# A change to a kernel

A Trainium2 kernel in raw Bass. Each change is traced through the code before it is run; then its result is given, and at the end why.

## The inputs

From the reference program:

~~~python
kernel_name = 'mk_decoder_postln_d1_seqx_r8_197fe4'
~~~

The reference program's inputs, by name, type and shape:

~~~text
x: float32 [16, 56, 256]
ctx_1024: float32 [16, 1500, 128]
L0_attn_Wq: float32 [16, 256, 16]
L0_attn_bq: float32 [16, 16]
L0_attn_Wk: float32 [16, 256, 16]
L0_attn_bk: float32 [16, 16]
L0_attn_Wv: float32 [16, 256, 16]
L0_attn_bv: float32 [16, 16]
L0_attn_Wo: float32 [256, 256]
L0_attn_bo: float32 [256]
L0_xattn_Wq: float32 [256, 2048]
L0_xattn_Wk: float32 [128, 2048]
L0_xattn_Wv: float32 [128, 2048]
L0_xattn_Wo: float32 [2048, 256]
L0_xattn_gq: float32 [128]
L0_xattn_gk: float32 [128]
L0_ffn_proj1: float32 [1024, 256]
L0_ffn_proj1_bias: float32 [1024]
L0_ffn_proj2: float32 [256, 1024]
L0_ffn_proj2_bias: float32 [256]
L0_ffn_gate_w: float32 [256, 8]
~~~

## The kernel

This version passes the check below. Parts that the changes do not touch are left out, as marked.

~~~python
import concourse.bass as bass
from concourse import mybir
from contextlib import ExitStack
F32 = mybir.dt.float32
F32R = mybir.dt.float32r
ALU = mybir.AluOpType
ACT = mybir.ActivationFunctionType
AX = mybir.AxisListType
B, T, E = 16, 56, 256
C, SK = 128, 1500
NH, HD = 16, 16
XH, XD = 16, 128
FF = 1024
P = 128
TOK = B * T
NT = TOK // P
EC = E // P
KT = 12
KP = SK // KT
UH = 8
UW = UH * T
# ... lines 22 to 39 left out
def self_attention(nc, outer, a, ident, gains, x_nat, xT, yT, x1T_hi, x1T_lo, qo, wk_parts, xq_lo, vo_stored):
    ctx = ExitStack()
    with ctx:
        def sb(name, shape, dt=F32):
            return ctx.enter_context(nc.sbuf_tensor(name, shape, dt))
        def sem(name):
            return outer.enter_context(nc.semaphore(name))
        PAIRS = B // 2
# ... lines 48 to 55 left out
        parity = sb("sa_parity", [P, 2])
        qT = sb("sa_qT", [P, EC, TOK + 8])
        kT2 = sb("sa_kT2", [P, EC, 2, TOK])
        vbd = sb("sa_vbd", [P, B, NH // 2, 2 * HD])
# ... lines 60 to 77 left out
        WQ_PART = EC * XH * XD // PAIRS
        FIRST_QUARTER = (0, 4)
# ... lines 80 to 102 left out
        GROUPS = (0, 4), (4, NT)
        def sync(sp):
            for n in range(2):
                cols = slice(n * UW, (n + 1) * UW)
# ... lines 107 to 123 left out
        def gpsimd(pool):
# ... lines 125 to 127 left out
            def shift(p):
                pr = probs[:, p % NP, :, 0:T]
                pool.wait_ge(max_ready, p + 1)
                pool.tensor_tensor(pr, pr, rmax[:, p % NP, :].unsqueeze(2).broadcast_to([P, NH, T]),
                                   ALU.subtract).then_inc(shifted, 1)
# ... lines 133 to 143 left out
            for p in range(PAIRS):
# ... lines 145 to 148 left out
                if p in LO_AT:
                    i = LO_AT.index(p)
                    part = slice(FIRST_QUARTER[i] * WQ_PART, (FIRST_QUARTER[i] + 1) * WQ_PART)
                    pool.wait_ge(xq_hi_ready, i + 1)
                    pool.tensor_tensor(xq_lo[:, part], xwq[:, part], xq_hi[:, part].bitcast(F32), ALU.subtract
                                       ).then_inc(xq_lo_ready, 1)
        def scalar(act):
            act.dma_start(wq[:, :, :], a.sa_wq.rearrange("(k p) n -> p k n", p=P)).then_inc(q_loaded, 16)
            act.dma_start(bias[:, :, :], a.sa_bias).then_inc(bias_loaded, 16)
            act.dma_start(parity[:, :], a.parity).then_inc(bias_loaded, 16)
# ... lines 159 to 168 left out
            def take_v(m):
# ... lines 170 to 172 left out
                act.activation(vbd[0:T, 4 * m:4 * m + 4, :, 0:HD],
                               ps[0:T, m, :].rearrange("p (b g d) -> p b g d", b=4, d=HD),
                               ACT.Copy).then_inc(v_low, 1)
# ... lines 176 to 179 left out
            def take_pT(p):
# ... lines 181 to 183 left out
                act.activation(pT[:, p % 2, :, :], ps[:, 0:2, :].rearrange("p k (g q) -> p (k g) q", q=P),
                               ACT.Copy).then_inc(pT_ready, 1)
# ... lines 186 to 190 left out
            def take_vo(m):
                act.wait_ge(vo_mm, m + 1)
                act.activation(vo[:, m * 2 * E:(m + 1) * 2 * E], ps[:, VO_BANK, :], ACT.Copy).then_inc(vo_ready, 1)
            def table(g):
                tiles = slice(*GROUPS[g])
                act.wait_ge(ln_table, g + 1)
                act.activation(lnl[:, tiles], lna[:, tiles], ACT.Ln).then_inc(ln_log, 1)
                act.wait_ge(ln_log, g + 1)
                act.activation(lny[:, tiles], lnl[:, tiles], ACT.Exp, scale=-0.5).then_inc(ln_est, 1)
            def x1T_high(n):
                act.wait_ge(x1T_mm, n + 1)
                act.activation(x1T_hi[:, :, n * P:(n + 1) * P],
                               ps[:, X1_BANKS[n], 0:EC * P].rearrange("p (k t) -> p k t", k=EC),
                               ACT.Copy).then_inc(hi_ready, 1)
# ... lines 205 to 208 left out
            for p in range(PAIRS):
# ... lines 210 to 214 left out
                if p in HI_AT:
                    if p == HI_AT[0]:
                        act.wait_ge(xwq_loaded, 16)
                    quarter = FIRST_QUARTER[HI_AT.index(p)]
                    part = slice(quarter * WQ_PART, (quarter + 1) * WQ_PART)
                    act.activation(xq_hi[:, part], xwq[:, part], ACT.Copy).then_inc(xq_hi_ready, 1)
# ... lines 221 to 226 left out
        def scalar_late(act):
            for n in range(*GROUPS[1]):
                act.wait_ge(x1T_mm, n + 1)
                act.activation(x1T_hi[:, :, n * P:(n + 1) * P],
                               ps[:, X1_BANKS[n], 0:EC * P].rearrange("p (k t) -> p k t", k=EC),
                               ACT.Copy).then_inc(hi_ready, 1)
        def x1T_low(dve, n):
            dve.wait_ge(hi_ready, n + 1)
            dve.tensor_tensor(x1T_lo[:, :, n * P:(n + 1) * P],
                              ps[:, X1_BANKS[n], 0:EC * P].rearrange("p (k t) -> p k t", k=EC),
                              x1T_hi[:, :, n * P:(n + 1) * P].bitcast(F32), ALU.subtract).then_inc(lo_ready, 1)
        def vector(dve):
# ... lines 239 to 241 left out
            for m in range(4):
                i, n = divmod(m, 2)
                dve.wait_ge(kT_mm, m + 1)
                for par in range(2):
                    dve.tensor_scalar(kT2[:, i, par, n * UW:(n + 1) * UW], ps[:, 4 + m, 0:UW],
                                      bias[:, 1, i:i + 1], parity[:, par:par + 1],
# ... lines 248 to 282 left out
            def variances(g):
                tiles = slice(*GROUPS[g])
                dve.wait_ge(stat_ready, tiles.stop)
                dve.tensor_scalar(lna[:, tiles], mv[:, tiles, 1], LN_EPS, None, ALU.add).then_inc(ln_table, 1)
            def normalise(g):
                tiles = slice(*GROUPS[g])
                dve.wait_ge(ln_table, g + 1)
                dve.wait_ge(ln_est, g + 1)
                link(rsqrt_refine(dve, link, lny[:, tiles], lna[:, tiles], lnt[:, tiles]))
                for n in range(*GROUPS[g]):
                    dve.tensor_scalar(z[:, n, :], z[:, n, :], mv[:, n, 0:1], lny[:, n:n + 1],
                                      ALU.subtract, ALU.mult).then_inc(x1_ready, 1)
# ... lines 295 to 329 left out
        def tensor(pe):
            pe.wait_ge(warm_set, 1)
            for _ in range(WARM):
# ... lines 333 to 357 left out
            def scores(p):
# ... lines 359 to 364 left out
                for e in range(2):
                    b = 2 * p + e
                    for i in range(EC):
                        for r in range(4):
                            rows = slice(32 * r, 32 * r + 32)
# ... lines 370 to 444 left out
def query_path(nc, outer, a, ident, gains, x1T_hi, x1T_lo, qo, wk_parts, xq_lo, wk_in, ctxT_in, wk_loaded, ctxT_loaded,
               x_nat, vo_stored, attention):
    ctx = ExitStack()
    with ctx:
        def sb(name, shape, dt=F32):
            return ctx.enter_context(nc.sbuf_tensor(name, shape, dt))
        def sem(name):
            return outer.enter_context(nc.semaphore(name))
# ... lines 453 to 457 left out
        WQ_PART = QH * XD
        PART_AT = {1: 1, 4: 5, 8: 2, 11: 6, 15: 3, 18: 7}
# ... lines 460 to 506 left out
        def tensor(pe):
            def project(v):
# ... lines 509 to 517 left out
                out, rows, cols = ps[:, v % 4, :], slice(n * P, (n + 1) * P), slice(quarter * 512, (quarter + 1) * 512)
# ... lines 519 to 549 left out
        def gpsimd(pool):
# ... lines 551 to 554 left out
            for v in range(V):
# ... lines 556 to 563 left out
                pool.tensor_tensor(rt[:, i, :], c15[:, :].broadcast_to([P, QH]), rt[:, i, :], ALU.subtract).then_inc(newton, 1)
                pool.wait_ge(newton, 4 * v + 4)
                pool.tensor_tensor(rs[:, i, :], rs[:, i, :], rt[:, i, :], ALU.mult).then_inc(rs_ready, 1)
                if v in PART_AT:
                    part = slice(PART_AT[v] * WQ_PART, (PART_AT[v] + 1) * WQ_PART)
                    pool.wait_ge(wq_hi_ready, sum(u <= v for u in PART_AT))
                    pool.tensor_tensor(xq_lo[:, part], xwq[:, part], xq_hi[:, part].bitcast(F32), ALU.subtract
                                       ).then_inc(wq_lo_ready, 1)
        def scalar(act, beside):
            act.wait_ge(gains_ready, 1)
            act.wait_ge(c15_set, 2)
            for v in range(LAST):
# ... lines 576 to 582 left out
                if TURN_LAG <= v < V + TURN_LAG:
# ... lines 584 to 588 left out
                    act.activation(qhT[:, quarter % 2, :, n * P:(n + 1) * P],
                                   ps[:, 4 + w % 2, :].rearrange("p (g t) -> p g t", g=QH),
                                   ACT.Copy, scale=gqk[:, 0:1]).then_inc(qhT_ready, 1)
# ... lines 592 to 599 left out
                if v in PART_AT:
                    part = slice(PART_AT[v] * WQ_PART, (PART_AT[v] + 1) * WQ_PART)
                    act.activation(xq_hi[:, part], xwq[:, part], ACT.Copy).then_inc(wq_hi_ready, 1)
                for m in products_at(v):
                    if m == 0:
                        act.wait_ge(vo_stored, 32)
                    if m % 2 == 0:
                        act.wait_ge(qp_mm, m + 1)
                        act.activation(q_prime(m), ps[:, 6, 0:UW], ACT.Copy).then_inc(qp_taken[0], 1)
# ... lines 609 to 641 left out
class Phase:
# ... lines 643 to 646 left out
    def at(self, per_phase, const):
        if self.pair is None:
            return per_phase * self.b + const
        return self.pair * (2 * per_phase) + (per_phase * self.i + const)
    def parity(self):
        return (self.i if self.b is None else self.b) % 2
    def within(self, first, last):
        return self.b is None or first <= self.b <= last
    def tokens(self):
        start = self.at(T, 0)
        return slice(start, start + T) if self.pair is None else bass.ds(start, T)
def each_phase(body):
    for b in range(-1, B + 1):
        body(Phase(b))
def wait(eng, s, value):
    if not isinstance(value, int) or value > 0:
        eng.wait_ge(s, value)
STEPS = 2 * KT
SHIFT_LAG = KT + 2
EXP_LAG = SHIFT_LAG + 1
# ... lines 667 to 678 stand in the diff
QW = UW // QC
MAX_TURN, MAX_SPREAD = 1, 2
LAST_SHIFTS = {2: (-12, -10), 3: (-8, -6), 4: (-4, -2)}
EARLY_STATS = (B - 1, 16, 0), (B - 1, 18, 1), (B, 4, 2), (B, 5, 3), (B, 18, 4), (B, 18, 5)
def pos_s(ph, j):
    h, t = divmod(j, KT)
    if ph.b is not None:
        u = 2 * ph.b + h
        return KT * u + t + (u - 2 + (t > TD) if u >= 2 else 0)
    return ph.at(2 * (KT + 1), (KT + 1) * h + t - 2 + (t > TD))
def pos_d(ph, h):
    if ph.b is not None:
        u = 2 * ph.b + h
        return min(KT * u + TD + 1, STEPS * B) + u - 2
    return ph.at(2 * (KT + 1), (KT + 1) * h + TD - 1)
def bank_s(ph, j):
    h, t = divmod(j, KT)
    return pos_s(ph, j) % 2 if ph.b is not None else (h + t + (t > TD)) % 2
def bank_d(ph, h):
    return pos_d(ph, h) % 2 if ph.b is not None else (h + TD + 1) % 2
def closes(ph, j):
    return j % KT == (TD_LAST if ph.b == B and j >= KT else TD) and (
        ph.b is None or 2 <= 2 * ph.b + j // KT <= 2 * B + 1)
def splits_den(ph, j):
    return j >= 0 and ph.b != B and j % KT == TD - 2 and closes(ph, j + 2)
def lagged(ph, j, lag):
    y = j - lag
    return y if ph.b is None or 0 <= STEPS * ph.b + y < STEPS * B else None
def ended_half(ph, h):
    return ph.b is None or 1 <= 2 * ph.b + h <= 2 * B
def lagged_pair(ph, j, lag):
    y = lagged(ph, j, lag)
    return y if y is not None and y % 2 == 0 else None
# ... lines 712 to 719 stand in the diff
    last = ph.b + y // STEPS == B - 1 and y // KT % 2
# ... lines 721 to 729 stand in the diff
SPLIT_PAIRS = KT // 2 - 1
def pairs_split(ph, y):
    return ph.at(2 * SPLIT_PAIRS, SPLIT_PAIRS * (y // KT) + y % KT // 2)
# ... lines 733 to 739 stand in the diff
    return [divmod(i, XH) for i in range(first, last)]
def vector_heads(ph):
    return UH if ph.b == -1 else WH
def split_at(ph, j):
    if j % 4 or not ph.within(-1, 14):
        return None
    if j == 20:
        return (2, 0) if ph.within(-1, 13) else None
    return (1, j // 4 + 1)
def cross_attention(nc, a, qo, wk_parts, ctxT_in, ctxT_lo, probs, probs_r, wk_in, wk_loaded, ctxT_loaded, vo, vo_loaded,
                    mlp, attention, query):
    ctx = ExitStack()
    with ctx:
        def sb(name, shape, dt=F32):
            return ctx.enter_context(nc.sbuf_tensor(name, shape, dt))
        def sem(name):
            return ctx.enter_context(nc.semaphore(name))
        wk_hi, wk_lo = wk_parts[:, 0, :], wk_parts[:, 1, :]
        ctxT_hi = sb("xa_ctxT_hi", [P, 2, KT, KP], F32R)
        nat_r = overlay(nc, "xa_nat_r", [KP, 2, KT, C], F32R)
        ctx_nat = sb("xa_ctx_nat", [KP, 2, KT, C])
        nat_hi = sb("xa_nat_hi", [KP, len(SPLIT_TILES), C], F32R)
# ... lines 762 to 764 left out
        scores = sb("xa_scores", [P, SC, UH, T])
# ... lines 766 to 773 left out
        ss = sb("xa_ss", [KP, KT, XH])
        lg = sb("xa_lg", [KP, KT // 2, XH])
        nt = lg
        rk = sb("xa_rk", [KP, 2, KT, XH])
        ones = sb("xa_ones", [KP, 1])
        ones_r = sb("xa_ones_r", [KP, 1], F32R)
        c15 = sb("xa_c15", [KP, 1])
        ident = sb("xa_ident", [P, P], F32R)
        ident_in = probs[:, NPR - 1, 0:P]
        qmax = sb("xa_qmax", [QW, QC], F32R)
        k_ps = ctx.enter_context(nc.psum_tensor("xa_k_ps", [P, 3, 512], F32))
        max_ps = ctx.enter_context(nc.psum_tensor("xa_max_ps", [P, 512], F32))
        s_ps = ctx.enter_context(nc.psum_tensor("xa_s_ps", [P, 2, 512], F32))
        o_ps = ctx.enter_context(nc.psum_tensor("xa_o_ps", [P, 2, 512], F32))
        def score_slot(ph, j):
            return scores[0:KP, ph.at(STEPS, j) % SC, :, :].rearrange("p h q -> p (h q)")
        def score_pair(ph, y):
            slot = ph.at(STEPS, y) % SC
            return scores[0:KP, slot:slot + 2, :, :].rearrange("p s h q -> p s (h q)")
        def gmax_pair(y):
            return gmax[:, (y // KT) % 2, :].unsqueeze(1).broadcast_to([KP, 2, UW])
# ... lines 795 to 805 stand in the diff
            if ph.b == -1:
                return scores[0:KP, KT + 4 * (j % 2):KT + 4 * (j % 2) + 3, :, :].rearrange("p s h q -> p (s h q)")[:, 0:UH * XD]
            return sq[:, j % 2, :]
        wk_hi_ready, wk_lo_ready, ones_set = (
            sem("xa_wk_hi_ready"), sem("xa_wk_lo_ready"), sem("xa_ones_set"))
        nat_loaded = [sem(f"xa_nat_loaded{i}") for i in range(2)]
        part_loaded = [[sem(f"xa_part_loaded{i}_{c}") for c in range(KT // 4)] for i in range(2)]
        hi_ready, lo_ready = sem("xa_hi_ready"), sem("xa_lo_ready")
        qhi_ready, qlo_ready = sem("xa_qhi_ready"), sem("xa_qlo_ready")
        k_done, squared, summed = sem("xa_k_done"), sem("xa_squared"), sem("xa_summed")
        mean_ready, ln_ready, table_ready, rk_ready = (
            sem("xa_mean_ready"), sem("xa_ln_ready"), sem("xa_table_ready"), sem("xa_rk_ready"))
        den_ln, den_table, den_step = (
            sem("xa_den_ln"), sem("xa_den_table"), sem("xa_den_step"))
        nat_hi_ready, nat_lo_ready, p_hi_ready, p_lo_ready = (
            sem("xa_nat_hi_ready"), sem("xa_nat_lo_ready"), sem("xa_p_hi_ready"), sem("xa_p_lo_ready"))
        newton, eps_set = sem("xa_newton"), sem("xa_eps_set")
        den_hi_ready, den_lo_ready, ones_r_set = sem("xa_den_hi_ready"), sem("xa_den_lo_ready"), sem("xa_ones_r_set")
        s_done, s_taken = sem("xa_s_done"), sem("xa_s_taken")
        max_done, gmax_ready = sem("xa_max_done"), sem("xa_gmax_ready")
        ident_loaded, ident_ready = sem("xa_ident_loaded"), sem("xa_ident_ready")
        max_turned, qmax_ready, max_spread = sem("xa_max_turned"), sem("xa_qmax_ready"), sem("xa_max_spread")
        vector_shifted, pool_shifted, exp_done, den_done, pv_done = (
# ... lines 829 to 834 left out
        def _(sp):
            def load_part(ph, c):
# ... lines 837 to 839 left out
                sp.dma_start(ctxT_in[:, to.parity(), 2 * c:2 * c + 2, :].rearrange("c t p -> c (t p)"),
                             src[:, 2 * c * KP:(2 * c + 2) * KP]).then_inc(part_loaded[to.parity()][c // 2], 16)
            def load_nat(ph):
                src = a.ctx[ph.b].rearrange("(p t) c -> p (t c)", t=KT) if ph.b is not None else \
                    a.ctx[bass.ds(ph.at(1, 0), 1)].rearrange("o (p t) c -> (o p) (t c)", t=KT)
                sp.dma_start(ctx_nat[:, ph.parity(), :, :].rearrange("p t c -> p (t c)"), src
                             ).then_inc(nat_loaded[ph.parity()], 16)
            def body(ph):
# ... lines 848 to 852 left out
                if ph.within(-1, 14):
                    wait(sp, pv_done, ph.at(STEPS, 0))
# ... lines 855 to 858 left out
                if ph.b == B - 1:
                    sp.wait_ge(k_done, 2 * STEPS * B)
                    sp.dma_start(vo[:, :, :], a.vo).then_inc(vo_loaded, 16)
                    sp.wait_ge(summed, STEPS * B)
                    mlp.load_x1(sp)
                if ph.b == B:
                    sp.wait_ge(s_done, pos_s(Phase(B - 1), STEPS - 1) + 1)
                    sp.wait_ge(max_turned, 2 * B)
                    mlp.load_first(sp)
                    sp.wait_ge(exp_done, STEPS * (B - 1) + 18)
                    sp.wait_ge(p_hi_ready, SPLIT_PAIRS * (2 * B - 1) + 2)
# ... lines 870 to 880 left out
        def _(pool):
            def q_low(ph, h):
                pool.wait_ge(qhi_ready, ph.at(2, h + 1))
                pool.tensor_tensor(q_lo[:, h, :, :], qo[:, UH * h:UH * h + UH, ph.tokens()],
                                   q_hi[:, h, :, :].bitcast(F32), ALU.subtract).then_inc(qlo_ready, 1)
            def split_low(ph, c):
                i = ph.parity()
                pool.wait_ge(hi_ready, ph.at(KT // 2, c + 1))
                pool.tensor_tensor(ctxT_lo[:, i, 2 * c:2 * c + 2, :], ctxT_in[:, i, 2 * c:2 * c + 2, :],
                                   ctxT_hi[:, i, 2 * c:2 * c + 2, :].bitcast(F32), ALU.subtract).then_inc(lo_ready, 1)
            def refine_rk(ph, ahead, g):
                n = 3 if ahead else 2
                rk_g = rk[:, ph.shift(ahead).parity(), g, :]
# ... lines 894 to 898 left out
                pool.tensor_tensor(nt[:, :, :], c15[:, :].unsqueeze(2).broadcast_to([KP, KT // 2, XH]), nt[:, :, :],
                                   ALU.subtract).then_inc(newton, 1)
# ... lines 901 to 908 left out
            def body(ph):
                if ph.b == -1:
                    q_low(Phase(0), 0)
                for j in range(STEPS):
# ... lines 913 to 915 left out
                    if splits_den(ph, j - 1):
                        pool.wait_ge(den_hi_ready, ph.at(2, h - 1))
                        pool.tensor_tensor(den_lo[:, :], den[:, :], den_hi[:, :].bitcast(F32), ALU.subtract
# ... lines 919 to 922 left out
                    for step, ahead, g in ((13, 1, slice(0, 6)), (1, 0, slice(6, 12))):
# ... lines 924 to 926 left out
                    if y is not None and not vector_shifts(y) and not (ph.b == B and y >= -KT):
                        if y % KT == 2 * VS:
                            pool.wait_ge(gmax_ready, ph.at(2, y // KT + 1))
                            pool.wait_ge(max_done, ph.at(2 * (KT - 1), (KT - 1) * (y // KT + 1)))
                        pool.tensor_tensor(score_pair(ph, y), score_pair(ph, y), gmax_pair(y), ALU.subtract
                                           ).then_inc(pool_shifted, 1)
                    y = lagged_pair(ph, j, DEN_LAG)
                    if y is not None and y % KT:
                        wait(pool, exp_done, ph.at(STEPS, y + 2))
                        if y % KT == 2:
                            wait(pool, den_done, ph.at(2 * ADDS, ADDS * (y // KT)))
                            so_far = probs_pair(y - 2)
                        else:
                            wait(pool, den_done, ph.at(2 * ADDS, ADDS * (y // KT) + y % KT // 2 - 1))
                            so_far = den2[:, :, :]
                        pool.tensor_tensor(den2[:, :, :], probs_pair(y), so_far, ALU.add).then_inc(den_done, 1)
                    y = lagged_pair(ph, j, FOLD_LAG)
                    if y is not None and y % KT == KT - 2:
                        before = Phase(ph.b, ph.pair, ph.i) if h else ph.shift(-1)
                        if before.b is None or 2 * before.b + 1 - h >= 2:
                            wait(pool, s_done, pos_d(before, 1 - h) + 1)
                        wait(pool, den_done, ph.at(2 * ADDS, ADDS * (y // KT + 1) - 1))
                        pool.tensor_tensor(den[:, :], den2[:, 0, :], den2[:, 1, :], ALU.add).then_inc(den_done, 1)
                    y = lagged_pair(ph, j, LOW_LAG)
# ... lines 951 to 957 stand in the diff
                                           ).then_inc(p_lo_ready, 1)
                    if ph.within(0, 15):
# ... lines 960 to 966 stand in the diff
            mlp.gpsimd_tail(pool, pv_done)
        @block.scalar
        def _(act):
            def q_high(ph, h):
                act.activation(q_hi[:, h, :, :], qo[:, UH * h:UH * h + UH, ph.tokens()], ACT.Copy
                               ).then_inc(qhi_ready, 1)
            def split_high(ph, c):
                i = ph.parity()
                if ph.within(0, 1) and ph.b is not None:
                    act.wait_ge(ctxT_loaded[i], 16)
                else:
                    act.wait_ge(part_loaded[i][c // 2], 32 * (ph.b // 2) if ph.b is not None else
                                ph.pair * 32 + 32 * (ph.i // 2))
                if ph.within(2, B):
                    act.wait_ge(s_done, pos_s(ph.shift(-2), KT + 2 * c + 1) + 1)
                act.activation(ctxT_hi[:, i, 2 * c:2 * c + 2, :], ctxT_in[:, i, 2 * c:2 * c + 2, :],
                               ACT.Copy).then_inc(hi_ready, 1)
            def body(ph):
                for j in range(STEPS):
                    h, t = divmod(j, KT)
# ... lines 987 to 989 left out
                    if ph.within(-1, 14):
                        wait(act, k_done, ph.at(2 * STEPS, 2 * STEPS + 2 * j + 1))
                        wait(act, summed, ph.at(STEPS, STEPS + j - 1))
                        act.activation(squares(ph, j)[:, 0:4 * XD], k_ps[0:KP, (2 * j) % 3, :], ACT.Square
                                       ).then_inc(squared, 1)
                    if t == MAX_SPREAD and ended_half(ph, h):
                        act.wait_ge(max_spread, ph.at(2, h))
                        wait(act, pool_shifted, ph.at(2 * GS, GS * (h - 2)))
                        act.activation(gmax[:, 1 - h, :], o_ps[0:KP, 1 - h, 0:UW], ACT.Copy).then_inc(gmax_ready, 1)
                    if closes(ph, j):
                        n = ph.at(2, h - 1)
                        act.wait_ge(s_done, pos_d(ph, h) + 1)
                        wait(act, o_taken, ph.at(2, h - 2))
                        act.activation(rden[:, :], s_ps[:, bank_d(ph, h), 0:UW], ACT.Ln).then_inc(den_ln, 1)
                        act.wait_ge(den_ln, n)
                        act.activation(rden[:, :], rden[:, :], ACT.Exp, scale=-1.0).then_inc(den_table, 1)
                    y = lagged_pair(ph, j, EXP_LAG)
                    if y is not None:
                        if vector_shifts(y) or ph.b == B and y >= -KT:
                            act.wait_ge(vector_shifted, vector_shifts_done(ph, y))
                        else:
                            act.wait_ge(pool_shifted, pool_shifts_done(ph, y))
                        wait(act, pv_done, ph.at(STEPS, y - NPR + 2))
# ... lines 1013 to 1019 stand in the diff
                            act.activation(p_hi[:, y // 2 % (NPR // 2), 1, :], score_slot(ph, y + 1), ACT.Exp
                                           ).then_inc(p_hi_ready, 1)
# ... lines 1022 to 1029 stand in the diff
                        for g in range(own, 4):
                            head = UH * (j % 2) + 4 + g
                            cols = k_ps[0:KP, (2 * j + 1) % 3, g * XD:(g + 1) * XD]
                            act.activation(cols, cols, ACT.Square, accum_out=ss[:, j // 2, head:head + 1])
                        act.activation(squares(ph, j)[:, 4 * XD:(4 + own) * XD],
                                       k_ps[0:KP, (2 * j + 1) % 3, 0:own * XD], ACT.Square).then_inc(squared, 1)
                    if splits_den(ph, j):
                        act.wait_ge(den_done, ph.at(2 * ADDS, ADDS * (h - 1)))
                        act.activation(den_hi[:, :], den[:, :], ACT.Copy).then_inc(den_hi_ready, 1)
                    for step, ahead, g in ((13, 1, slice(0, 6)), (1, 0, slice(6, 12))):
                        if j == step and ph.shift(ahead).within(0, 15):
                            n = ph.at(2, 3 if ahead else 2)
                            act.wait_ge(mean_ready, n)
                            act.activation(lg[:, :, :], ss[:, g, :], ACT.Ln, scale=1.0 / HALF).then_inc(ln_ready, 1)
                            act.wait_ge(ln_ready, n)
                            act.activation(rk[:, ph.shift(ahead).parity(), g, :], lg[:, :, :], ACT.Exp, scale=-0.5
                                           ).then_inc(table_ready, 1)
                    if t == 4 and ph.within(0, 15) and not (ph.b == 15 and h == 1):
                        if h == 1:
                            act.wait_ge(s_done, pos_s(ph, KT - 1) + 1)
                        elif ph.b != 0:
                            act.wait_ge(s_done, pos_s(ph.shift(-1), STEPS - 1) + 1)
                        q_high(ph.shift(h), 1 - h)
                    if ph.b == B and j == 6:
                        mlp.table(act, 0, 0, 1)
            def beside(c):
                if 0 <= c < 4:
                    if c == 0:
                        act.wait_ge(wk_loaded, 16)
                    part = slice(c * 512, (c + 1) * 512)
                    act.activation(wk_hi[:, part], wk_in[:, part], ACT.Copy).then_inc(wk_hi_ready, 1)
# ... lines 1061 to 1065 left out
            act.activation(ident[:, :], ident_in, ACT.Copy).then_inc(ident_ready, 1)
            act.wait_ge(ones_set, 2)
            act.activation(ones_r[:, :], ones[:, :], ACT.Copy).then_inc(ones_r_set, 1)
            act.wait_ge(query.x1_stored, 16)
            act.wait_ge(query.qp_mm, query.products)
            act.wait_ge(query.qp_taken[1], query.products // 2)
            q_high(Phase(0), 0)
            each_phase(body)
            mlp.scalar_tail(act)
        @block.vector
        def _(dve):
            link = linker(dve, mlp.dve_chain)
            def body(ph):
                for j in range(STEPS):
                    h, t = divmod(j, KT)
                    if ph.b == 0 and j == 0:
                        dve.wait_ge(mlp.whi_stored, 32)
                        dve.wait_ge(mlp.wlo_stored, 32)
                    if ph.within(0, 15):
                        wait(dve, s_done, pos_s(ph, j) + 1)
                        if j in (0, 6):
                            dve.wait_ge(rk_ready, ph.at(2, 1 + j // 6))
                        raw = s_ps[0:KP, bank_s(ph, j), 0:UW].rearrange("p (g q) -> p g q", q=T)
                        key_scale = rk[:, ph.parity(), t, UH * h:UH * h + UH].unsqueeze(2).broadcast_to([KP, UH, T])
                        if t == 0:
                            wait(dve, max_done, ph.at(2 * (KT - 1), (KT - 1) * h))
                            dve.tensor_tensor(max_ps[0:KP, 0:UW].rearrange("p (g q) -> p g q", q=T), raw, key_scale,
                                              ALU.mult)
                        wait(dve, exp_done, ph.at(STEPS, j - SC + 1))
                        dve.tensor_tensor(scores[0:KP, ph.at(STEPS, j) % SC, :, :], raw, key_scale, ALU.mult
                                          ).then_inc(s_taken, 1)
                    if t == MAX_TURN and ended_half(ph, h):
                        dve.wait_ge(max_turned, ph.at(2, h))
                        dve.tensor_reduce(qmax[:, :],
                                          o_ps[0:QW, 1 - h, 0:QC * KP].rearrange("p (c k) -> p c k", c=QC),
                                          AX.X, ALU.max).then_inc(qmax_ready, 1)
                    if (ph.within(-1, 14) and j >= 1) or (ph.within(0, 15) and j == 0):
                        i = (j - 1) % STEPS
                        of = ph if j >= 1 else ph.shift(-1)
                        dve.wait_ge(squared, ph.at(2 * STEPS, 2 * STEPS + 2 * j))
                        dve.tensor_reduce(ss[:, i // 2, UH * (i % 2):UH * (i % 2) + vector_heads(of)],
                                          squares(of, i).rearrange("p (g d) -> p g d", d=XD), AX.X, ALU.add
                                          ).then_inc(summed, 1)
                    if ph.within(0, 15) and t >= 1:
                        dve.wait_ge(s_taken, pos_s(ph, j) + 1)
                        wait(dve, max_done, ph.at(2 * (KT - 1), (KT - 1) * h + t - 1))
                        if t == KT - 1:
                            wait(dve, max_turned, ph.at(2, h))
                        dve.tensor_tensor(cmax[0:KP, :] if t == KT - 1 else max_ps[0:KP, 0:UW], score_slot(ph, j),
                                          max_ps[0:KP, 0:UW], ALU.max).then_inc(max_done, 1)
                    for step, ahead, g in ((13, 1, slice(0, 6)), (1, 0, slice(6, 12))):
                        if not ph.shift(ahead).within(0, 15):
                            continue
                        n = 3 if ahead else 2
                        if j == step:
                            dve.wait_ge(summed, ph.at(STEPS, STEPS + KT if ahead else STEPS))
# ... lines 1122 to 1125 left out
                    pairs = [KT * (h - 1) + VECTOR_SHIFTS[t]] if t in VECTOR_SHIFTS and ended_half(ph, h) else []
                    if ph.b == B:
                        pairs = list(LAST_SHIFTS.get(j, ()))
                    for y in pairs:
                        if y % KT == 0:
                            dve.wait_ge(gmax_ready, ph.at(2, y // KT + 1))
                        dve.tensor_tensor(score_pair(ph, y), score_pair(ph, y), spread_pair(y), ALU.subtract
# ... lines 1133 to 1136 left out
                    if ph.b == B and j == 5:
                        mlp.variances(dve, 0, 0, 1)
                    if ph.b == B and j == 9:
                        mlp.normalise(dve, link, 0, 0, 1)
                    if closes(ph, j):
# ... lines 1142 to 1145 left out
                        dve.scalar_tensor_tensor(rden[:, :], rd, 2.0, rden[:, :], ALU.subtract, ALU.mult
                                                 ).then_inc(s_taken, 1)
                        dve.wait_ge(s_taken, pos_d(ph, h) + 1)
                        dve.wait_ge(pv_done, ph.at(STEPS, KT * (h - 1)))
                        dve.scalar_tensor_tensor(qo[:, UH * h:UH * h + UH, ph.shift(-1).tokens()],
                                                 o_ps[:, h, 0:UW].rearrange("p (g q) -> p g q", q=T), -1.0,
                                                 rden[:, :].rearrange("p (g q) -> p g q", q=T), ALU.mult, ALU.mult
                                                 ).then_inc(o_taken, 1)
            def beside(c):
                if 1 <= c <= 4:
                    part = slice((c - 1) * 512, c * 512)
                    dve.wait_ge(wk_hi_ready, c)
                    dve.tensor_tensor(wk_lo[:, part], wk_in[:, part], wk_hi[:, part].bitcast(F32), ALU.subtract
# ... lines 1159 to 1168 left out
        def _(pe):
            def three(out, l_hi, l_lo, r_hi, r_lo, first=True, last=True):
                pe.matmul(out, l_hi, r_hi, start=first, stop=False)
                pe.matmul(out, l_hi, r_lo, start=False, stop=False)
                return pe.matmul(out, l_lo, r_hi, start=False, stop=last)
            def project_k(ph, j, c):
                if ph.b == -1 and j < 2:
                    pe.wait_ge(wk_lo_ready, 2 * j + c + 1)
                i, t, cols = ph.shift(1).parity(), j // 2, slice((2 * (j % 2) + c) * 512, (2 * (j % 2) + c + 1) * 512)
                return three(k_ps[0:KP, (2 * j + c) % 3, :], ctxT_hi[:, i, t, :], ctxT_lo[:, i, t, :],
                             wk_hi[:, cols], wk_lo[:, cols])
            def turn_max(ph, h):
                wait(pe, max_done, ph.at(2 * (KT - 1), (KT - 1) * h))
                wait(pe, o_taken, ph.at(2, h - 2))
                for c in range(QC):
                    mm = pe.transpose(o_ps[0:QW, 1 - h, c * KP:(c + 1) * KP],
                                      cmax[0:KP, c * QW:(c + 1) * QW], ident[0:KP, 0:KP].bitcast(F32))
                mm.then_inc(max_turned, 1)
            def spread_max(ph, h):
                pe.wait_ge(qmax_ready, ph.at(2, h))
                for c in range(QC):
                    mm = pe.matmul(o_ps[0:KP, 1 - h, c * QW:(c + 1) * QW],
# ... lines 1191 to 1193 left out
            def body(ph):
                for j in range(STEPS):
                    h, t = divmod(j, KT)
                    if ph.within(-1, 14):
# ... lines 1198 to 1200 left out
                        wait(pe, squared, ph.at(2 * STEPS, 2 * STEPS + 2 * j - 2))
                        project_k(ph, j, 0).then_inc(k_done, 1)
                    if ph.within(0, 15):
# ... lines 1204 to 1206 left out
                        wait(pe, s_taken, pos_s(ph, j) - 1)
                        i = ph.parity()
                        three(s_ps[0:KP, bank_s(ph, j), 0:UW], ctxT_hi[:, i, t, :], ctxT_lo[:, i, t, :],
                              q_hi[:, h, :, :].rearrange("p g q -> p (g q)"),
                              q_lo[:, h, :, :].rearrange("p g q -> p (g q)")).then_inc(s_done, 1)
                    if closes(ph, j):
                        out = s_ps[:, bank_d(ph, h), 0:UW]
                        wait(pe, s_taken, pos_d(ph, h) - 1)
                        if ph.b == B:
# ... lines 1216 to 1221 left out
                            pe.wait_ge(den_lo_ready, ph.at(2, h - 1))
                            pe.matmul(out, ones_r[:, 0:1].broadcast_to([KP, P]), den_lo[:, :],
                                      start=False, stop=True).then_inc(s_done, 1)
                    if ph.b == 0 and j == KT:
                        pe.wait_ge(ones_set, 2)
                        pe.wait_ge(ident_ready, 1)
                        pe.wait_ge(ones_r_set, 1)
                    if t == MAX_TURN and ended_half(ph, h):
                        turn_max(ph, h)
                    if t == MAX_SPREAD and ended_half(ph, h):
                        spread_max(ph, h)
                    if ph.within(-1, 14):
                        wait(pe, squared, ph.at(2 * STEPS, 2 * STEPS + 2 * j - 1))
                        project_k(ph, j, 1).then_inc(k_done, 1)
                    y = lagged(ph, j, PV_LAG)
                    if y is not None:
                        ty, hy, of = y % KT, (y // KT) % 2, ph.shift(y // STEPS)
                        if ty == 0:
                            pe.wait_ge(vector_shifted, vector_shifts_done(ph, y + KT - 2))
                            pe.wait_ge(gmax_ready, ph.at(2, y // KT + 1))
# ... lines 1242 to 1253 stand in the diff
                            wait(pe, exp_done, ph.at(STEPS, y + 1))
                            pe.matmul(o_ps[:, hy, 0:UW], ctx_nat[:, of.parity(), ty, :], probs[0:KP, y % NPR, :],
                                      start=(ty == 0), stop=False).then_inc(pv_done, 1)
                    for n, head in early_products(ph, j):
                        if n == 0 and head == 0:
                            pe.wait_ge(vo_loaded, 16)
                            pe.wait_ge(squared, 2 * STEPS * B)
                        mm = pe.matmul(mlp.early_bank(n), qo[:, head, n * P:(n + 1) * P], vo[:, head, :],
                                       start=(head == 0), stop=(head == XH - 1))
                        if head == XH - 1:
                            mm.then_inc(mlp.z_mm, 1)
            attention.tensor(pe)
            query.tensor(pe)
            each_phase(body)
            mlp.tensor_tail(pe, o_taken)
class Arrays:
    pass
def overlay_after(nc, space, name, shape, dt=F32):
    with nc.sbuf_tensor(name + "_space", [P, space // 4], F32):
        return overlay(nc, name, shape, dt)
class OutputAndMlp:
    FC = FF // P
    NHB = 4
    GROUPS = ((0, 4), (4, 7)), ((0, 4), (4, 6), (6, 7))
# ... lines 1278 to 1283 left out
    def __init__(self, nc, ctx, a, qo, vo):
        def sem(name):
            return ctx.enter_context(nc.semaphore(name))
# ... lines 1287 to 1291 left out
        p_hi_at = ctx_nat_at + 4 * (2 * KT + len(SPLIT_TILES)) * C
        q_hi_at = p_hi_at + 4 * NPR * UW
        scores_at = q_hi_at + 4 * 2 * 2 * UW
        sq_at = scores_at + 4 * SC * UW
# ... lines 1296 to 1318 left out
        self.wraw = [overlay_after(nc, at, f"ws_raw{i}", [P, EC * FF]) for i, at in enumerate((scores_at, p_hi_at))]
        self.wlo = [overlay_after(nc, at, f"ws_lo{i}", [P, EC * FF], F32R) for i, at in enumerate((scores_at, p_hi_at))]
        self.whi = overlay_after(nc, scores_at + 4 * UW * 5, "ws_hi", [P, EC * FF], F32R)
        with nc.psum_tensor("om_ps", [P, 8, 512], F32) as ps:
# ... lines 1323 to 1367 left out
    def split_weights(self, pool, m):
        i, c = divmod(m, 4)
        part = slice(512 * c, 512 * (c + 1))
# ... lines 1371 to 1374 left out
        pool.tensor_copy(self.whi[:, part], self.wraw[i][:, part]).then_inc(self.whi_made, 1)
        pool.wait_ge(self.whi_made, m + 1)
        pool.tensor_tensor(self.wlo[i][:, part], self.wraw[i][:, part], self.whi[:, part].bitcast(F32), ALU.subtract
# ... lines 1378 to 1383 left out
    def gpsimd_tail(self, pool, pv_done):
        pool.wait_ge(pv_done, STEPS * B)
# ... lines 1386 to 1389 left out
    def table(self, act, i, g, count):
        tiles = slice(*self.GROUPS[i][g])
        act.wait_ge(self.ln_a, count)
        act.activation(self.lnl[:, i, tiles], self.lna[:, i, tiles], ACT.Ln).then_inc(self.ln_l, 1)
        act.wait_ge(self.ln_l, count)
        act.activation(self.lny[:, i, tiles], self.lnl[:, i, tiles], ACT.Exp, scale=-0.5).then_inc(self.ln_y, 1)
    def x2T_high(self, act, n):
        act.wait_ge(self.x2T_mm, n + 1)
        act.activation(self.x2T_hi[:, :, n * P:(n + 1) * P],
                       self.ps[:, self.TURN_BANKS[n], 0:EC * P].rearrange("p (k t) -> p k t", k=EC),
                       ACT.Copy).then_inc(self.x2T_hi_ready, 1)
    def scalar_tail(self, act):
# ... lines 1402 to 1406 left out
        for m in range(2 * FC):
# ... lines 1408 to 1419 left out
            act.activation(self.hT_hi[:, f, n * UW:(n + 1) * UW], h_in[:, m % NHB, :], ACT.Copy
# ... lines 1421 to 1434 left out
    def variances(self, dve, i, g, count):
        tiles = slice(*self.GROUPS[i][g])
        dve.wait_ge(self.stat_ready, NT * i + tiles.stop)
        dve.tensor_scalar(self.lna[:, i, tiles], self.mv[:, tiles, 1], LN_EPS, None, ALU.add).then_inc(self.ln_a, 1)
    def normalise(self, dve, link, i, g, count):
        tiles, z, lny = slice(*self.GROUPS[i][g]), self.z, self.lny
        dve.wait_ge(self.ln_a, count)
        dve.wait_ge(self.ln_y, count)
        link(rsqrt_refine(dve, link, lny[:, i, tiles], self.lna[:, i, tiles], self.lnt[:, i, tiles]))
        for n in range(*self.GROUPS[i][g]):
            dve.tensor_scalar(z[:, n, :], z[:, n, :], self.mv[:, n, 0:1], lny[:, i, n:n + 1],
                              ALU.subtract, ALU.mult).then_inc(self.out_ready if i else self.x2_ready, 1)
    def x2T_low(self, dve, n):
        dve.wait_ge(self.x2T_hi_ready, n + 1)
        dve.tensor_tensor(self.x2T_lo[:, :, n * P:(n + 1) * P],
                          self.ps[:, self.TURN_BANKS[n], 0:EC * P].rearrange("p (k t) -> p k t", k=EC),
                          self.x2T_hi[:, :, n * P:(n + 1) * P].bitcast(F32), ALU.subtract).then_inc(self.x2T_lo_ready, 1)
    def vector_tail(self, dve, link):
# ... lines 1453 to 1458 left out
        for m in range(2 * FC):
# ... lines 1460 to 1468 left out
            dve.tensor_tensor(self.hT_lo[:, f, n * UW:(n + 1) * UW], h_in[:, m % NHB, :],
                              hT_hi[:, f, n * UW:(n + 1) * UW].bitcast(F32), ALU.subtract).then_inc(self.h_lo_ready, 1)
# ... lines 1471 to 1478 left out
    def tensor_tail(self, pe, o_taken):
        FC, ps, ident = self.FC, self.ps, self.ident
        def three(out, l_hi, l_lo, r_hi, r_lo, first, last):
            pe.matmul(out, l_hi, r_hi, start=first, stop=False)
            pe.matmul(out, l_hi, r_lo, start=False, stop=False)
            return pe.matmul(out, l_lo, r_hi, start=False, stop=last)
        def project_last(first, last):
            for h in range(first, last):
# ... lines 1487 to 1495 left out
        def up(n):
            pe.wait_ge(self.x2T_lo_ready, self.HALF_TILES[n])
            for f in range(FC):
# ... lines 1499 to 1504 left out
                for k in range(EC):
                    cols = slice(n * UW, (n + 1) * UW)
                    mm = three(ps[:, self.UP_BANKS[m % 4], 0:UW], self.w1_hi[:, k, f * P:(f + 1) * P],
# ... lines 1508 to 1510 left out
        pe.wait_ge(o_taken, 2 * B - 1)
# ... lines 1512 to 1515 left out
        pe.wait_ge(o_taken, 2 * B)
# ... lines 1517 to 1521 left out
        for n in range(NT):
# ... lines 1523 to 1527 left out
            rows = slice(n * P, (n + 1) * P)
            for f in range(FC):
                mm = three(ps[:, self.DOWN_BANKS[n % 4], 0:E], self.hT_hi[:, f, rows], self.hT_lo[:, f, rows],
                           self.w2_hi[:, f, :], self.w2_lo[:, f, :], f == 0, f == FC - 1)
            mm.then_inc(self.y_mm, 1)
def program(nc, a):
    with ExitStack() as outer:
        vo_loaded = outer.enter_context(nc.semaphore("vo_loaded"))
        with ExitStack() as ctx:
# ... lines 1537 to 1539 left out
            ctx.enter_context(nc.sbuf_tensor("qo_space", [P, XH * TOK], F32))
# ... lines 1541 to 1562 left out
def kernel(**inputs):
# ... lines 1564 to 1575 left out
    host = {
# ... lines 1577 to 1579 left out
        "ctxT": ctx.reshape(B, KP, KT, C).transpose(0, 3, 2, 1).reshape(B, C, SK),
# ... lines 1581 to 1591 left out
        "parity": np.stack([(rows // HD + 1) % 2, rows // HD % 2], axis=1).astype(np.float32),
# ... lines 1593 to 1605 left out
    return r.results[0]["out"].reshape(B, T, E)
~~~

## The check

Each version is built for the chip and then run in the instruction-level simulator with its race detector on. The run must end, and the outputs must be finite and agree with the reference within bounds. A version can fail by a data race, a semaphore race, a deadlock, NaN or inf, wrong values, a read of memory that it has not written, or a refusal by the build. The simulator fills memory that was never written with NaN and refuses most reads of bytes that still belong to an earlier tile.

## Change 1, to the kernel above

~~~diff
--- before.py
+++ after.py
@@ -667,12 +667,13 @@
 DEN_LAG = EXP_LAG + 2
 FOLD_LAG = DEN_LAG + 1
 ADDS = KT // 2
-PV_LAG = EXP_LAG + 5
+PV_LAG = EXP_LAG + 6
 LOW_LAG = EXP_LAG + 3
-TD = 8
+TD = 9
 TD_LAST = 6
 NPR = 8
 EARLY = 6
+EARLY_STEPS = 18
 WH = 6
 QC = 4
 HALF = 0.5 * XD ** -0.5
@@ -712,8 +713,8 @@
 def adds_done(ph, y):
     half, k = y // KT, y % KT // 2
     return ph.at(2 * ADDS, ADDS * half + max(k, 1))
-VECTOR_SHIFTS = {2: 0, 4: 2, 6: 4, 7: 6}
-VS, GS = 4, 2
+VECTOR_SHIFTS = {2: 0, 3: 2, 5: 4, 7: 6, 8: 8}
+VS, GS = 5, 1
 def vector_shifts(y):
     return y % KT < 2 * VS
 def vector_shifts_done(ph, y):
@@ -721,9 +722,20 @@
     return ph.at(2 * VS, VS * (y // KT) + (y % KT // 2 + 1 if last else min(y % KT // 2 + 1, VS)))
 def pool_shifts_done(ph, y):
     return ph.at(2 * GS, GS * (y // KT) + y % KT // 2 + 1 - VS)
-PAIR_SPLITS = (0, 2, 1, 1, 2, 2)
+PAIR_SPLITS = (0, 2, 2, 2, 2, 2)
 SPLIT_TILES = [2 * i + o for i, n in enumerate(PAIR_SPLITS) for o in range(2 - n, 2)]
-NAT_PARTS = ((2, 4), (5, 6), (7, 12))
+LAST_SPLITS = (0, 1, 1, 1, 1, 1)
+NAT_PARTS = slice(2, 4), slice(4, 6), slice(6, 12)
+LAST_PARTS = slice(3, 6, 2), slice(7, 8), slice(9, 12, 2)
+NAT_ENDS = 4, 6, KT
+def tiles_of(part):
+    return list(range(KT))[part]
+def split_tiles(ph, y):
+    return (LAST_SPLITS if ph.b + y // STEPS == B - 1 else PAIR_SPLITS)[y % KT // 2]
+def nat_parts(ph):
+    return LAST_PARTS if ph.b == B - 1 else NAT_PARTS
+def nat_place(ph, tile):
+    return [t for part in nat_parts(ph) for t in tiles_of(part)].index(tile)
 NAT_HI_AT = {17: (0, 1), 21: (2,)}
 NAT_LO_AT = {18: (0, 1), 23: (2,)}
 SC = 20
@@ -733,7 +745,7 @@
 def early_products(ph, j):
     if ph.b == B - 1 and j >= 4:
         first, last = 3 * (j - 4), 3 * (j - 3)
-    elif ph.b == B and j < STEPS - TD + 2:
+    elif ph.b == B and j < EARLY_STEPS:
         first, last = 3 * (STEPS - 4) + 2 * j, 3 * (STEPS - 4) + 2 * (j + 1)
     else:
         return []
@@ -795,11 +807,11 @@
         def spread_pair(y):
             return o_ps[0:KP, (y // KT) % 2, 0:UW].unsqueeze(1).broadcast_to([KP, 2, UW])
         def nat_part(nat, ph, part):
-            return nat[:, ph.parity(), slice(*NAT_PARTS[part]), :]
-        def nat_hi_part(part):
-            first, last = NAT_PARTS[part]
-            at = SPLIT_TILES.index(first)
-            return nat_hi[:, at:at + last - first, :]
+            return nat[:, ph.parity(), nat_parts(ph)[part], :]
+        def nat_hi_part(ph, part):
+            tiles = tiles_of(nat_parts(ph)[part])
+            at = nat_place(ph, tiles[0])
+            return nat_hi[:, at:at + len(tiles), :]
         def probs_pair(y):
             return probs[0:KP, y % NPR:y % NPR + 2, :]
         def squares(ph, j):
@@ -951,7 +963,7 @@
                     if y is not None and y % KT:
                         pool.wait_ge(p_hi_ready, pairs_split(ph, y))
                         pool.wait_ge(den_done, adds_done(ph, y))
-                        first = 2 - PAIR_SPLITS[y % KT // 2]
+                        first = 2 - split_tiles(ph, y)
                         slots = slice(y % NPR + first, y % NPR + 2)
                         pool.tensor_tensor(probs_r[0:KP, slots, :], probs[0:KP, slots, :],
                                            p_hi[:, y // 2 % (NPR // 2), first:2, :].bitcast(F32), ALU.subtract
@@ -960,7 +972,7 @@
                         for part in NAT_LO_AT.get(j, ()):
                             pool.wait_ge(nat_hi_ready, ph.at(len(NAT_PARTS), part + 1))
                             pool.tensor_tensor(nat_part(nat_r, ph, part), nat_part(ctx_nat, ph, part),
-                                               nat_hi_part(part).bitcast(F32), ALU.subtract).then_inc(nat_lo_ready, 1)
+                                               nat_hi_part(ph, part).bitcast(F32), ALU.subtract).then_inc(nat_lo_ready, 1)
                     if t == 6 and ph.within(0, 15) and not (ph.b == 15 and h == 1):
                         q_low(ph.shift(h), 1 - h)
             each_phase(body)
@@ -1013,7 +1025,7 @@
                         if ph.b is None or STEPS * ph.b + y >= NPR:
                             wait(act, den_done, adds_done(ph, y - NPR))
                         act.activation(probs_pair(y), score_pair(ph, y), ACT.Exp).then_inc(exp_done, 2)
-                        if PAIR_SPLITS[y % KT // 2] == 2:
+                        if split_tiles(ph, y) == 2:
                             act.activation(p_hi[:, y // 2 % (NPR // 2), :, :], score_pair(ph, y), ACT.Exp
                                            ).then_inc(p_hi_ready, 1)
                         elif y % KT:
@@ -1022,8 +1034,8 @@
                     if ph.within(0, 15):
                         for part in NAT_HI_AT.get(j, ()):
                             act.wait_ge(nat_loaded[ph.parity()], nat_loads(ph))
-                            wait(act, pv_done, ph.at(STEPS, NAT_PARTS[part][1] - KT))
-                            act.activation(nat_hi_part(part), nat_part(ctx_nat, ph, part), ACT.Copy).then_inc(nat_hi_ready, 1)
+                            wait(act, pv_done, ph.at(STEPS, NAT_ENDS[part] - KT))
+                            act.activation(nat_hi_part(ph, part), nat_part(ctx_nat, ph, part), ACT.Copy).then_inc(nat_hi_ready, 1)
                     if ph.within(-1, 14):
                         own = vector_heads(ph) - 4
                         act.wait_ge(k_done, ph.at(2 * STEPS, 2 * STEPS + 2 * j + 2))
@@ -1242,12 +1254,12 @@
                             wait(pe, o_taken, ph.at(2, y // KT - 1))
                             if hy == 0:
                                 pe.wait_ge(nat_loaded[of.parity()], nat_loads(of))
-                        for part, (first, _) in enumerate(NAT_PARTS):
-                            if hy == 0 and ty == first:
+                        for part, tiles in enumerate(nat_parts(of)):
+                            if hy == 0 and ty == tiles.start:
                                 pe.wait_ge(nat_lo_ready, of.at(len(NAT_PARTS), part + 1))
-                        if ty in SPLIT_TILES:
+                        if ty % 2 >= 2 - split_tiles(ph, y):
                             pe.wait_ge(p_lo_ready, pairs_split(ph, y))
-                            three(o_ps[:, hy, 0:UW], nat_hi[:, SPLIT_TILES.index(ty), :],
+                            three(o_ps[:, hy, 0:UW], nat_hi[:, nat_place(of, ty), :],
                                   nat_r[:, of.parity(), ty, :], p_hi[:, y // 2 % (NPR // 2), ty % 2, :],
                                   probs_r[0:KP, y % NPR, :], False, ty == KT - 1).then_inc(pv_done, 1)
                         else:
~~~

### Trace

**Step 1. Hunks, in order.**
- PV_LAG is EXP_LAG+6, TD goes from 8 to 9, and EARLY_STEPS is 18. These touch the s_ps banks, pos_s/pos_d, pv_done lags and den closing.
- VECTOR_SHIFTS has five entries; VS=5, GS=1. These touch vector_shifted, pool_shifted and scores.
- PAIR_SPLITS is (0,2,2,2,2,2), so SPLIT_TILES is 2..11 and nat_hi grows from 8 to 10 tiles. LAST_SPLITS, LAST_PARTS, NAT_ENDS and the helpers are new.
- early_products ends at EARLY_STEPS, formerly STEPS-TD+2 = 18.
- nat_part and nat_hi_part take slices that depend on the phase.
- The Pool p_lo split, the Pool nat low split, the ACT exp split and the ACT nat high split use the new helpers.
- The PE nat_lo wait, the split test and the nat_hi index use them too.

**Step 2. Lags.** EXP_LAG = 12+2+1 = 15, DEN_LAG 17, FOLD_LAG 18, LOW_LAG 18, PV_LAG 21 (was 20). Phase B has STEPS=24 trips, and PV's y=j-21 would be 2 at j=23. For ph.b=B, `lagged` requires STEPS*B+y < STEPS*B, so y<0. The last product y=-1 falls at j=20, within 24. At the start, y=0 of phase 0 falls at j=21.

**Step 3. Positions with TD=9.** Does the denominator slot stay consistent between pos_s and pos_d? For u≥2, pos_s = 12u+t+u-2+(t>9), and pos_d = min(12u+10, 384)+u-2. Scores t=0..9 occupy 12u+u-2+0..9, the denominator 12u+10+u-2, and t=10 lands at 12u+10+u-2+1. This is consistent. PE issues the scores at j=TD before `closes`, so the order matches. The symbolic form is pos_d = 26·per + 13h+TD-1 with u=2b+h: 13u+8, and numerically 13u+8. bank_d gives (h+10)%2, and 13u+8 has parity h. bank_s is h+t+(t>9) against 13u+t-2+..., parity matching. At u=32, 12·32+10 exceeds 384, so pos_d=384+30=414; u=33 gives 415. Score 383 (u=31, t=11) is 372+11+29+1=413. Good.

**Step 4. Denominator timing.** Is the fold done before `closes`? Half u's last pair y%KT=10 folds at j=y+18, so 28 after its half start, i.e. t=4 two halves later. For `closes` at t=9 in half h, the half being closed is the one whose PV ends, n=2b+h-1. With half u-2 complete at step 12(u-2)+28 = 12u+4, the fold precedes t=9 and also t=7 (TD-2, splits_den). The Pool step is splits_den(ph, j-1), t=8. PE's den_lo wait is at t=9. The unchanged wait on den_done, `ph.at(2*ADDS, ADDS*(h-1))`, is 6·(2b+h-1), the end of half 2b+h-2.

For phase B, h=1: TD_LAST=6 at j=18. The last half is half 31, fold at j-18=-2, so j=16. splits_den excludes B. Phase B, h=0 closes at t=9, j=9; half 30's fold is at y=-14, j=4. Good.

**Step 5. PV end and rden use.** DVE at `closes` waits `pv_done, ph.at(STEPS, KT*(h-1))`. For h=0 this is 24b-12: PV y=-13 of the phase, issued at j=8 on PE. `closes` at j=9 on PE precedes that? PE at j=9 issues the denominator after PV at j=8, so PE has already issued it. Under the old values it was j=7 and TD=8. For h=1, y=-1 at j=20, j=KT+9=21 closes. Good. In phase B, closing is at j=18 while the last PV is at j=20; does PE ever wait on what DVE does after closing? After j=18, PE runs PV y=-3..-1. Early products end at j<18. DVE waits for pv_done while PE needs exp_done and p_lo_ready only for these products. ACT rden at j=18 needs s_done 415+1, issued at PE's j=18. PE at j=18 then runs PV y=-3, which needs p_lo of y=-4, on Pool at j=14; that was issued before. p_hi of y=-2 is on ACT at j=13. ACT's j=18 rden follows, so nothing blocks.

**Step 6. o_ps reuse.** PV of half hy uses o_ps[hy]. turn_max(ph,h) at t=1 writes o_ps[1-h], spread at t=2, waiting o_taken ph.at(2,h-2). For h=0, b: it writes o_ps bank 1 and waits o_taken 2b-2, meaning halves ..2b-3, the previous user of bank 1. Half 2b-3's take is DVE n = 2b'+h'-1 = 2b-2 count, i.e. closing at 2b'+h'=2b-1, t=9 of the previous half. DVE's issue there is before; DVE's qmax reduce is at t=1. Order holds. PV ty=0 for half u starts at step 12u+21, i.e. t=9 of half u+1. The spread value is read by vector shifts, now at t=2,3,5,7,8 of half u+1 (`KT*(h-1)+VECTOR_SHIFTS[t]`). PE waits `vector_shifted, vector_shifts_done(ph, y+KT-2)` = min(6,5): VS·u+5, all five shifts, with the last at t=8 before t=9. DVE at t=8 needs gmax_ready from t=2. Good. For the last half, `last` gives 6: LAST_SHIFTS at j=2,3,4 carry six pairs. The range is y -12..-2, count y%KT//2+1 = 6. Half 31's total is 5·31+6.

PE also must have o_ps[hy] spread after the prior PV; unchanged.

**Step 7. Shift before exp.** Exp of y occurs at j=y+15, so for pairs 0,2,4,6,8 at t=3,5,7,9,11 of half u+1. Vector shifts happen at t=2,3,5,7,8. DVE issue at t=7 for pair 6 precedes ACT's t=9. Pool's pair 10 is at y+14: t=0 of half u+2. ACT waits at t=1. The Pool condition is `y % KT == 2 * VS` =10, waiting gmax_ready and max_done 11·(u+1). Is pool_shifted count GS=1 right? pool_shifts_done gives u+5+1-5 = u+1. Good. gmax write at t=2 waits pool_shifted GS*(2b+h-2): ph.at(2,h-2). When ACT is at half w=2b+h, it writes gmax[1-h] for half w-1, previously used by half w-3; w-2 shifts done covers halves 0..w-3. Good.

The last half is skipped by Pool with `ph.b==B and y>=-KT`. ACT matches: `vector_shifts(y) or ph.b == B and y >= -KT`. Does half 31's pair 10 fall in phase B? y+14: y=-2, j=12 yes; all are y≥-12 with j≥2.

vector_shifts_done's `last` is `ph.b + y//STEPS == B-1 and y//KT%2`. In split_tiles the same sum, `ph.b + y // STEPS`, also appears without visible protection.

**Step 8. Is ph.b ever None?** `each_phase` is `for b in range(-1, B + 1): body(Phase(b))`. Phase(b) always carries b, and shift is left out but presumably builds from b. So nat_parts(ph) and split_tiles get integers.

**Step 9. p_hi counting.** SPLIT_PAIRS=5; every nonzero pair increments p_hi_ready once, either by the ==2 branch or by `elif y % KT`. Pair 0 has zero. In phase 15's halves LAST_SPLITS is 1, so the elif writes slot 1 only. Pool uses first=1 and PE uses ty%2≥1: odd tiles 3,5,7,9,11. For other phases, ty%2≥0 for pairs 1..5 and `ty%2>=2` false for pair 0. All three agree because each uses (ph,y). PE passes odd y; `y%KT//2` is the same pair and y//STEPS the same phase. pairs_split(ph,y) = 10b+5·(y//KT)+y%KT//2 counts pair k at k. Good.

probs_r and probs use slot y%NPR; the ring is 8, with 24 divisible by 8. p_hi has NPR//2 = 4 slots. Exp of y waits pv_done y-6, i.e. products through y-7; the pair that held the slots is y-8,y-7. At ACT step y+15, PV y-7 is on PE at step y+14. PE's PV y-7 needs p_lo of pair y-8 on Pool at step y+10. Forward progress holds.**Step 10. nat_hi lifetime.** nat_hi is a single buffer of `len(SPLIT_TILES)` = 10 tiles. NAT_PARTS places tiles 2..11 at 0..9; LAST_PARTS places tiles 3,5,7,9,11 at 0..4. Could phase 15's high split overwrite a tile that phase 14 still reads?
- Part 0, at ACT j=17, writes places 0,1, holding phase 14's tiles 2,3. It waits pv_done 24b+4-12, so tile 3 of the second half is done.
- Part 1 writes place 2, holding tile 4, and waits end 6.
- Part 2 writes places 3,4, holding tiles 5,6, and waits end 12.

Each is covered. For ordinary phases, places 0-1, 2-3 and 4-9 hold the same tiles again, with ends 4, 6, 12. Part 2's wait, 24b at ACT j=21, is met by PV y=-1 on PE at j=20.

**Step 11. First reads.** PE reads tile 2 of phase b at j=23 after nat_lo part 0 (Pool j=18). Part 2 (tile 6, next phase j=3) follows Pool j=23. Phase 15's starts are 3, 7 and 9; tile 5 is in part 0, tile 11 in the third part. Even tiles there take the fp32 branch on ctx_nat, which no phase-15 part rewrites. Whether nat_r shares bytes with ctx_nat is therefore immaterial. The stepped slices are free-dimension steps for ACT and Pool, equal in shape on both sides: [KP,2,C], [KP,1,C], [KP,2,C].

**Step 12. Early products.** The limit stays 18: 60+2·18 = 96 = 6·16. Tile 5 needs batches up to 767//56 = 13. PE at phase 15, j=9 waits o_taken 30-2 = 28, which covers batches 0..13. The earlier products at j=4..8 need only tile 0, batches 0..2.

**Step 13. Scores slot reuse.** DVE writes slot j waiting exp_done j-19, while ACT's second Exp, into p_hi, reads the same pair after that increment. Through phase 14, DVE's `squared` wait at step j-1 reaches ACT step j-2, later than the read at step j-5 on ACT's strict FIFO. In phase 15 that wait exists only at j=0. PE's p_lo knowledge at score j is pair j-22 with both PV_LAG 20 and 21 at even j; at odd j it drops by one pair. The slot freed five steps earlier leaves the read long past in time, but a printed wait ordering it in phase 15 was not found; lines 1204-1206 are left out. This stays open.

**Step 14. Space.** nat_hi grows by 2·128·4 = 1024 bytes per partition. The total cannot be formed. `p_hi_at` uses len(SPLIT_TILES), so the overlay addresses follow the growth.

**Step 15. Weighing.** The renumbered lags, shift counts, parts and split tests agree across all four engines. The riskiest new access is phase 15's compact rewrite of nat_hi, closed by `wait(act, pv_done, ph.at(STEPS, NAT_ENDS[part] - KT))`. What remains is the p_hi read of scores in phase 15 and the unseen space total. The forecast is a pass.

Verdict before the run: it passes the check (chance of passing: 73 in 100).

### Result

The version failed with a data race.

~~~text
RaceCondition: Single-core race (core 0)
WRITE(xa_scores) without proper synchronization with prior op READ(xa_scores) which is Activation instruction #2375, but this WRITE is only synchronized with Activation instructions through #2374.
Prior Instruction I-7373 : ACT Activation out=[dt.float32r@xa_p_hi_set+896:[[3584, 125], [1, 896]]] in=[dt.float32@xa_scores_set+6272:[[8960, 125], [1, 896]], 0, 1, 0] func=ActivationFunctionType.Exp  update:S[xa_p_hi_ready]++1
Current Instruction I-11528 : DVE TensorTensor wait:S[xa_exp_done]>=355 out=[dt.float32@xa_scores_set+6272:[[8960, 125], [1, 448]]] in=[dt.float32@xa_s_ps_set+512:[[1024, 125], [1, 448]], dt.float32@xa_rk_set+232:[[384, 125], [1, 8], [0, 56]]] op=AluOpType.mult  update:S[xa_s_taken]++1
~~~

## Trying a fix

Step 13 left this open: I-11528 is DVE's phase-15 `j=14` write (`exp_done>=355`, slot 14); I-7373 is the second Exp of pair 354, now reading both slots. With `TD` 9, `den_table` precedes that read. DVE must wait for `p_hi_ready`, 148 here.

~~~diff
--- before.py
+++ after.py
@@ -1105,4 +1105,6 @@
                                               ALU.mult)
                         wait(dve, exp_done, ph.at(STEPS, j - SC + 1))
+                        if ph.b == B - 1:
+                            dve.wait_ge(p_hi_ready, pairs_split(ph, j - SC))
                         dve.tensor_tensor(scores[0:KP, ph.at(STEPS, j) % SC, :, :], raw, key_scale, ALU.mult
                                           ).then_inc(s_taken, 1)
~~~

The new wait orders every phase-15 score write after the second Exp that read its slot. Its count is 150-5+3 = 148 at `j=14`, and 142 at `j=0`. ACT issues that Exp directly behind the one already awaited, so no cycle of waits arises, and no space is added. Earlier phases keep the `squared` order. The remaining risk is the unfinished end of the run: the compact `nat_hi` parts and the overlays of the tail. Chance of passing: 74 in 100.

The patched version passed the check.

The run confirms that ordering phase 15's score writes behind the second Exp clears the race; nothing was run on a chip. The patch cures the fault and keeps the whole change. Its wait adds no order at steps already covered by others. "With `TD` 9, `den_table` precedes that read" is true but not decisive: with `TD` 8 that signal, at `j=8`, precedes the `j=9` read too.

## Why change 1 failed

A buffer may be overwritten only after its last reader. The Trainium skill's "Trainium Architecture — The Big Picture" calls unsynchronised access to shared memory a real hazard: a late ACT could read the new scores. With the old `PAIR_SPLITS` entry of 1, the second Exp read only the odd slot, which DVE overwrites at `j=15`, after its `j=14` wait on `gmax_ready`. The even slot had no such cover.

The trace in hindsight. Step 13 reached the right place, "a printed wait ordering it in phase 15 was not found", and then left it open behind unseen lines and "long past in time". Step 15 still forecast a pass. Elapsed steps order nothing between ACT and DVE.

The step never compared the `PAIR_SPLITS` entries: entry 3 going from 1 to 2 adds a read of the even slot. Walking phase 15's printed waits would have pointed to this write. At `j=2` `gmax_ready` ties DVE to ACT's copy in that step. At `j=6` `rk_ready` likely ties only to ACT's table at `j=1`, through Pool lines that are left out. At `j=9` the tie through `den_table`, likely awaited in DVE's left-out lines, precedes ACT's Exp in that step. At `j=14` the wait on `exp_done` reaches only the first Exp of pair 354, and the next tie, `gmax_ready`, stands after DVE's score write. The patched version puts a wait before that write.

Step 13's arithmetic on PV lags holds, but it gives only pair 352 at `j=14`. Step 9 checked the split counts and not this new read's lifetime.

To carry over. When a change adds or widens a read after the instruction that increments the "done" semaphore, check that the overwriter of the buffer is ordered after that read too, by a wait on it or on something ordered after it, on each loop phase where other waits drop out.
